# A change to a kernel

A Trainium2 kernel in raw Bass. Each change is traced through the code before it is run; then its result is given, and at the end why.

## The inputs

The reference program's inputs, by name, type and shape:

~~~text
dense_ctx: float32 [512, 16]
ids: int32 [512, 39]
tbl_0: float32 [125000, 16]
tbl_1: float32 [1000, 16]
tbl_2: float32 [1250, 16]
tbl_3: float32 [12500, 16]
tbl_4: float32 [1250, 16]
tbl_5: float32 [1000, 16]
tbl_6: float32 [125000, 16]
tbl_7: float32 [1250, 16]
tbl_8: float32 [1000, 16]
tbl_9: float32 [1000, 16]
tbl_10: float32 [1000, 16]
tbl_11: float32 [12500, 16]
tbl_12: float32 [125000, 16]
tbl_13: float32 [12500, 16]
tbl_14: float32 [1250, 16]
tbl_15: float32 [125000, 16]
tbl_16: float32 [12500, 16]
tbl_17: float32 [1250, 16]
tbl_18: float32 [1250, 16]
tbl_19: float32 [125000, 16]
tbl_20: float32 [1250, 16]
tbl_21: float32 [1250, 16]
tbl_22: float32 [12500, 16]
tbl_23: float32 [1000, 16]
tbl_24: float32 [12500, 16]
tbl_25: float32 [125000, 16]
tbl_26: float32 [1250, 16]
tbl_27: float32 [125000, 16]
tbl_28: float32 [12500, 16]
tbl_29: float32 [125000, 16]
tbl_30: float32 [125000, 16]
tbl_31: float32 [1250, 16]
tbl_32: float32 [1000, 16]
tbl_33: float32 [125000, 16]
tbl_34: float32 [1000, 16]
tbl_35: float32 [125000, 16]
tbl_36: float32 [12500, 16]
tbl_37: float32 [1250, 16]
tbl_38: float32 [12500, 16]
W_top1: float32 [272, 512]
b_top1: float32 [512]
W_top2: float32 [512, 256]
b_top2: float32 [256]
W_top3: float32 [256, 1]
L0_rec_W0: float32 [1521, 128]
L0_rec_W1: float32 [4992, 128]
~~~

## The kernel

This version passes the check below. Parts that the changes do not touch are left out, as marked.

~~~python
from contextlib import ExitStack
import concourse.bass as bass
import concourse.mybir as mybir
import numpy as np
F = 39
D = 16
B = 512
O = 128
P = 128
TILES = B // P
PARTS = 3
R = PARTS * F
PAIRS = F * (F + 1) // 2
PT = 7
REST_T = PT - 1
REST_LO = slice(64, 64 + F)
SELECTS = 3
BASES = ((0, 5, 10, 13, 20), (0, 14, 3, 16, 21), (0, 8, 12, 14, 17))
CHAIN = (1, 3, 0, 2, 4)
LEAD = 2
CH = 512
CB = CH // D
CPT = P // CB
CHUNKS = TILES * CPT
SUBS = CH // P
SB = P // D
GW = F + 1
STEPS = CHUNKS * PT
SPT = CPT * PT
LAG = 5
B_RING = 2
DIRECT = [[1, 4], [], [], []]
WHOLE = 2
Z_LAG = 2
Z_RING = 6
F_RING = 3
RING = LAG + 2
assert RING == PT
LOOK_P = 125
LOOK_CUT = 112
LOOK_MAX = 1250
LOOKS = [19, 19, 10, 10]
LOOK_SPLIT = 9
HALF_B = 5
IDS_GROUP = 4
CUTS = [[19, 34], [26, 33], [22, 31], [22, 31]]
MATCH_RING = [4, 4, 5, 3]
REST_COLS = 192
FREE_FIRST = 8
W1_PIECES = 3
COPY_XI = PT - 1 + LAG
TURN_XI = COPY_XI + 2
REST_XI = TURN_XI + 1
G_AT = [TURN_XI + 4 + 2 * r for r in range(CH // P)]
TURN_A = 1
REST_XT = TURN_A + 1
FILL_A = 4
FILL_B = 3
LAST = STEPS - PT + G_AT[-1] + 1
EMBED_AT = [8, SPT + 2]
SPLIT_AT = [[], [8, 14, 19], [9, 16, 22], [9, 16, 22]]
X_AT = [[], [21, 22], [23, 24], [23, 24]]
A_AT = [0, 24, 25, 25]
B_AT = [0, 25, 26, 26]
S2_AT = SPT - PT + G_AT[-1] + 1
S2_STEPS = [SPT - 2] * (TILES - 2) + [12]
TOP_AT = [64, 92, 113, 120, 121]
MLP_AT = S2_AT + SPT * (TILES - 2) + 16
ZS_AT = [112, 114]
HID1, HID2, DC = 512, 256, 16
H1T, H2T = HID1 // P, HID2 // P
CTX_CHUNK = 6
CTX_AT = 9 * PT
CTX_ROWS = 96
XJ = 2
def direct(s):
    return s % PT in DIRECT[s // (CPT * PT)]
SPLITS = [sum(not direct(q) for q in range(s)) for s in range(STEPS)]
DIRECT_STEPS = [s for s in range(STEPS) if direct(s)]
def chunk_at(s, offset):
    i, rest = divmod(s - offset, PT)
    return i if rest == 0 and 0 <= i < CHUNKS else None
def build(nc, ids, row_numbers, small_tables, tables, order, dense_t, w0_pair, w0_mirror, w1,
          wt1, bt1, wt2, bt2, wt3, select, ident16, ident32, out):
    f32, bf16, f32r, i32, u8 = mybir.dt.float32, mybir.dt.bfloat16, mybir.dt.float32r, mybir.dt.int32, mybir.dt.uint8
    ACT, ALU = mybir.ActivationFunctionType, mybir.AluOpType
    rows_of = [tables[f].shape[0] for f in order]
    small = sum(n <= LOOK_MAX for n in rows_of)
    blocks_of = [n // LOOK_P for n in rows_of[:small]]
    classes = []
    for n in range(small):
        if classes and blocks_of[n] == blocks_of[classes[-1][0]]:
            classes[-1] = (classes[-1][0], n + 1)
        else:
            classes.append((n, n + 1))
    class_blocks = [blocks_of[lo] for lo, hi in classes]
    assert LOOKS[0] == LOOKS[1] == small and classes[0][1] < LOOKS[2] == LOOKS[3] <= LOOK_SPLIT + 1
    look_banks = [(0, LOOK_SPLIT), (LOOK_SPLIT, small)]
    ids_groups = [[(lo, min(lo + IDS_GROUP, n)) for lo in range(0, n, IDS_GROUP)] for n in LOOKS]
    ids_jobs = [(t, j) for j in range(2) for t in range(2)] + [(t, j) for t in range(2) for j in range(2, len(ids_groups[0]))]
    ids_jobs += [(t, j) for t in range(2, TILES) for j in range(len(ids_groups[t]))]
    ids_done = [4, 2 * len(ids_groups[0]), len(ids_jobs), len(ids_jobs)]
    groups = [list(zip([0] + cuts, cuts + [F])) for cuts in CUTS]
    looks = [(0, *classes[0]), (0, *classes[1]), (2, *classes[0]), (2, classes[1][0], LOOKS[2])]
    look_class = [0, 1, 0, 1]
    look_blocks = [class_blocks[k] for k in look_class]
    first_match = [sum(look_blocks[:j]) for j in range(len(looks) + 1)]
    split_no = {}
    for bt in range(TILES):
        for k in range(len(groups[bt])):
            split_no[bt, k] = len(split_no)
    ctx = ExitStack()
    with ctx:
        def sb(name, shape, dt=f32):
            return ctx.enter_context(nc.sbuf_tensor(name, shape, dt))
        def bank(name):
            return ctx.enter_context(nc.psum_tensor(name, [P, 512], f32))
        def sem(name):
            return ctx.enter_context(nc.semaphore(name))
        ids_sb = sb("ids_sb", [P, TILES, F], i32)
        feat = sb("feat", [P, 2, F * D])
# ... lines 122 to 132 left out
        id32 = sb("id32", [P, P])
        z = sb("z", [P, Z_RING, CH])
        z_hi = sb("z_hi", [P, RING, CH], f32r)
        z_lo = sb("z_lo", [P, RING, CH], f32r)
        w0p = sb("w0p", [P, PT, O])
        w0m = sb("w0m", [P, PT, O])
# ... lines 139 to 162 left out
        GATE = [0, 3 * P, B]
        early = GATE[1]
        zs_hi, zs_lo = ([w[:, k, 0:early] for k in range(2)] for w in (z_hi, z_lo))
        wt1_lo = [z_lo[:, k, :] for k in (PT - 1, 2)]
        wt2_hi, wt2_lo = (w[:, k:k + 2, :].rearrange("p k c -> p (k c)").rearrange("p (k h) -> p k h", h=HID2)
                          for w, k in ((z_hi, 2), (z_lo, 3)))
        w0_halves = [w[:, :, :].rearrange("p t o -> p (t o)")[:, k * early:(k + 1) * early] for w in (w0_hi, w0_lo) for k in range(2)]
        h1_hi = [z_hi[:, 4, 0:early], z_hi[:, 5, 0:early], z_hi[:, 6, 0:early], w0_halves[0]]
        h1_lo = [z_lo[:, 5, 0:early], w0_halves[1], w0_halves[2], w0_halves[3]]
        y_sb = sb("y_sb", [1, B])
        numbers = sb("numbers", [P, sum(class_blocks) + 2])
        pad = sb("pad", [P, REST_COLS])
        g_mem = g[:, :, :, :].rearrange("p s m b -> p (s m b)")
# ... lines 176 to 179 left out
        def lodge(home, size):
            at = taken.get(home, 0)
            taken[home] = at + size
            assert at + size <= homes[home].shape[1]
            return homes[home][:, at:at + size]
        table, table_top, table_bytes = [], [], []
        for (lo, hi), c in zip(classes, class_blocks):
# ... lines 187 to 209 left out
        ids_banks = [turn_bank, xi_bank, g_bank, s2_bank]
        looked_banks = [b_bank, l1_bank, [g_bank], [s2_bank]]
        ids_in = sem("ids_in")
        turner_in = sem("turner_in")
        numbers_in = sem("numbers_in")
        table_in = [sem(f"table_in{k}") for k in range(len(classes))]
        table_split = sem("table_split")
        ids_cast = sem("ids_cast")
        ids_rest = sem("ids_rest")
        ids_turned = sem("ids_turned")
        ids_taken = sem("ids_taken")
        matched = sem("matched")
        looked_up = sem("looked_up")
        embedded = sem("embedded")
        consts_in = sem("consts_in")
        w0_in = sem("w0_in")
        w1_in = sem("w1_in")
        mlp_in = sem("mlp_in")
        gathered = {key: sem(f"gathered{key[0]}_{key[1]}") for key in split_no}
        ctx_zeroed = sem("ctx_zeroed")
        ctx_in = sem("ctx_in")
        ctx_rounded = sem("ctx_rounded")
        ctx_split = sem("ctx_split")
        zero_src = sem("zero_src")
        rested = sem("rested")
        rest1 = sem("rest1")
        rest2 = sem("rest2")
        kept = sem("kept")
        turn_filled = [sem(f"turn_filled{k}") for k in range(4)]
        turn_taken = [sem(f"turn_taken{k}") for k in range(4)]
        chunk0_taken = sem("chunk0_taken")
        xt_hi_done = sem("xt_hi_done")
        w0_summed = sem("w0_summed")
        w0_rounded = sem("w0_rounded")
        w0_split = sem("w0_split")
        zeroed = sem("zeroed")
        ones_set = sem("ones_set")
        selected = sem("selected")
        product = sem("product")
        rounded = sem("rounded")
        remainder = sem("remainder")
        l1_used = sem("l1_used")
        xi_copied = sem("xi_copied")
        xit_hi_done = sem("xit_hi_done")
        diag_in = [sem(f"diag_in{j}") for j in range(2)]
        g_summed = sem("g_summed")
        g_copied = sem("g_copied")
        s2_done = sem("s2_done")
        z_copied = sem("z_copied")
        top_rounded = sem("top_rounded")
        top_split = sem("top_split")
        zs_rounded = sem("zs_rounded")
        zs_split = sem("zs_split")
        h1_rounded = sem("h1_rounded")
        h1_split = sem("h1_split")
        mlp_mm = sem("mlp_mm")
        mlp_act = sem("mlp_act")
        y_copied = sem("y_copied")
        y_out = sem("y_out")
        block = ctx.enter_context(nc.Block())
        fills = [[("x", 0, 0)], [("x", 0, 1)], [("a", 0, 0)], [("b", 0, 0)]]
        for s in range(LAST):
            bt, v = divmod(s, SPT)
            if (i := chunk_at(s, TURN_A)) is not None:
                fills[0].append(("xt", i, 0))
            if bt + 1 < TILES:
                for k, at in enumerate(X_AT[bt + 1]):
                    if v == at:
                        fills[k].append(("x", bt + 1, k))
            if (i := chunk_at(s, TURN_XI)) is not None:
                fills[1].append(("xi", i, 0))
            if (i := chunk_at(s, FILL_B)) is not None and (i + 1) % CPT:
                fills[1].append(("b", i + 1, 0))
            if (i := chunk_at(s, FILL_A)) is not None and (i + 1) % CPT:
                fills[0].append(("a", i + 1, 0))
            if bt + 1 < TILES and v == A_AT[bt + 1]:
                fills[0].append(("a", CPT * (bt + 1), 0))
            if bt + 1 < TILES and v == B_AT[bt + 1]:
                fills[1].append(("b", CPT * (bt + 1), 0))
        fill = {job: (k, n) for k, jobs in enumerate(fills) for n, job in enumerate(jobs)}
        def after(sems, *job):
            k, n = fill[job]
            return sems[k], n + 1
        MLP_MM = H1T + H2T + 1
        mlp_bank = [*b_bank, l1_bank[0], s2_bank, *b_bank]
        @block.gpsimd
        def _(pool):
            pool.wait_ge(ids_in, 16)
            sent, fills_done = 0, 0
            for bt in range(TILES):
                if bt >= 2:
                    pool.wait_ge(*after(turn_filled, "x", bt - 2, XJ - 1))
                for k, (lo, hi) in enumerate(groups[bt]):
                    for n in range(max(lo, LOOKS[bt]), hi):
                        if bt == 0 and sent >= FREE_FIRST:
                            pool.wait_ge(looked_up, sent - FREE_FIRST + 1)
                        if bt:
                            fills_done += 1
                            nc.gpsimd.memset(pad[:], 0.0).then_inc(rested, 1)
                            pool.wait_ge(rested, fills_done)
                        nc.gpsimd.indirect_dma_start(
                            feat[:, bt % 2, n * D:(n + 1) * D], None, tables[order[n]],
                            bass.IndirectOffsetOnAxis(ids_sb[:, bt, order[n]:order[n] + 1], 0)
                        ).then_inc(gathered[bt, k], 16)
                        sent += 1
        @block.sync
        def _(sp):
            def bring_table(k):
                for lo, hi in ((0, LOOK_CUT), (LOOK_CUT, LOOK_P)):
                    sp.dma_start(table[k][lo:hi, 0, :], small_tables[k][lo:hi, :]).then_inc(table_in[k], 16)
            sp.dma_start(ids_sb[:], ids).then_inc(ids_in, 16)
            sp.dma_start(id16[:], ident16).then_inc(turner_in, 16)
            sp.dma_start(numbers[:], row_numbers).then_inc(numbers_in, 16)
            bring_table(0)
            for k in range(1, len(classes)):
                bring_table(k)
            sp.dma_start(id32[:], ident32).then_inc(consts_in, 16)
            sp.dma_start(sel[:], select).then_inc(consts_in, 16)
            sp.dma_start(w0p[:], w0_pair.rearrange("t p o -> p t o")).then_inc(w0_in, 16)
            sp.dma_start(w0m[:], w0_mirror.rearrange("t p o -> p t o")).then_inc(w0_in, 16)
            sp.wait_ge(zeroed, 4)
            sp.wait_ge(ones_set, 2)
            for i in range(CHUNKS):
                sp.wait_ge(*after(turn_taken, "xt", i, 0))
                if i >= 2:
                    sp.wait_ge(g_summed, SUBS * (i - 1))
                for b in range(SB):
                    sp.dma_start(diag[b * D:(b + 1) * D, i % 2, :, :, b, :].bitcast(f32),
                                 xt[b * D:(b + 1) * D, i % 2, :, :, :].bitcast(f32)).then_inc(diag_in[i % 2], 16)
                if i == CTX_CHUNK:
                    sp.wait_ge(ctx_zeroed, 1)
                    for lo in range(0, CTX_ROWS, 32):
                        sp.dma_start(ctx_whole[lo:lo + DC, 0, :], dense_t).then_inc(ctx_in, 16)
                        sp.dma_start(ctx_whole[lo:lo + DC, 1, :], wt1[2 * P:2 * P + DC, :]).then_inc(ctx_in, 16)
                if i < W1_PIECES:
                    if i == 0:
                        sp.wait_ge(looked_up, first_match[-1])
                    m = slice(i * F // W1_PIECES, (i + 1) * F // W1_PIECES)
                    sp.dma_start(w1_sb[:, m, :], w1.rearrange("(m n) o -> n m o", n=O)[:, m, :]).then_inc(w1_in, 16)
                if i == W1_PIECES:
                    sp.dma_start(wt1_sb[:], wt1[0:2 * P, :].rearrange("(k p) h -> p k h", p=P)).then_inc(mlp_in, 16)
                    sp.dma_start(wt2_sb[:], wt2.rearrange("(k p) h -> p k h", p=P)).then_inc(mlp_in, 16)
                    sp.dma_start(wt3_sb[:], wt3).then_inc(mlp_in, 16)
                    sp.dma_start(bt1_sb[:], bt1).then_inc(mlp_in, 16)
                    sp.dma_start(bt2_sb[:], bt2).then_inc(mlp_in, 16)
            sp.wait_ge(y_copied, 2)
            sp.dma_start(out.rearrange("b o -> o b"), y_sb[:]).then_inc(y_out, 16)
            sp.wait_ge(y_out, 16)
        @block.scalar
        def _(act):
            def take_x(bt, k, first=0, signal=None):
                end = CB if signal else P
                act.wait_ge(*after(turn_filled, "x", bt, k))
                nc.scalar.activation(
                    xs[:, bt % 2, first:end, k * D // XJ:(k + 1) * D // XJ],
                    turn_banks[k][0:R, :].bitcast(bf16).rearrange("p (d b) -> p b d", b=P)[:, first:end, :],
                    ACT.Copy).then_inc(signal or turn_taken[k], 1)
            def take_factor(name, i):
                act.wait_ge(*after(turn_filled, name, i, 0))
                if i >= F_RING:
                    act.wait_ge(product, PT * (i - F_RING + 1))
                k = fill[name, i, 0][0]
                nc.scalar.activation(factors[:, i % F_RING, "ab".index(name), :], turn_banks[k][:],
                                     ACT.Copy).then_inc(turn_taken[k], 1)
            def take_xt(i):
                act.wait_ge(*after(turn_filled, "xt", i, 0))
                if i >= 2:
                    act.wait_ge(diag_in[i % 2], 16 * SB * (i // 2))
                nc.scalar.activation(xt[:, i % 2, 0, :, 0:F],
                                     turn_bank[:, 0:SUBS * GW].rearrange("p (s m) -> p s m", m=GW)[:, :, 0:F],
                                     ACT.Copy).then_inc(xt_hi_done, 1)
            def take_ids(job):
                t, j = ids_jobs[job]
                lo, hi = ids_groups[t][j]
                act.wait_ge(ids_turned, job + 1)
                k = next(k for k, look in enumerate(looks) if look[0] <= t < look[0] + 2 and look[1] <= lo < look[2])
                nc.scalar.activation(ids16[k][:, t - looks[k][0], lo - looks[k][1]:hi - looks[k][1], :],
                                     ids_banks[job % len(ids_banks)][0:LOOK_P, 0:(hi - lo) * P].rearrange(
                                         "p (n b) -> p n b", b=P),
                                     ACT.Copy).then_inc(ids_taken, 1)
            def split_table(k, first, end):
                act.wait_ge(table_in[k], 32)
                nc.scalar.activation(table_top[k][:, 1:PARTS, :, first:end, :, 1].rearrange("p k n c d -> p k n (c d)"),
                                     table_bytes[k][:, 0:2, :, first * D:end * D], ACT.Copy).then_inc(table_split, 1)
            def embed(t):
                if t < 2:
                    act.wait_ge(looked_up, first_match[2])
                    banks = look_banks
                else:
                    act.wait_ge(looked_up, first_match[-1])
                    banks = [(0, LOOKS[t])]
# ... lines 401 to 407 left out
            def keep_top(bt, k):
                lo, hi = groups[bt][k]
                if lo < LOOKS[bt]:
                    act.wait_ge(embedded, (2, 4, 5, 6)[bt])
                if hi > LOOKS[bt]:
                    act.wait_ge(gathered[bt, k], 16 * (hi - max(lo, LOOKS[bt])))
                if bt:
                    act.wait_ge(*after(turn_filled, "x", bt - 1, XJ - 1))
                nc.scalar.activation(parts[:, :, 0, lo:hi], feat_top[:, bt % 2, lo:hi, :, 1].rearrange("p m d -> p d m"),
                                     ACT.Copy).then_inc(kept, 1)
            def keep_next(bt, k):
                lo, hi = groups[bt][k]
                act.wait_ge(rest1, split_no[bt, k] + 1)
                nc.scalar.activation(parts[:, :, 1, lo:hi], rest_top[:, lo:hi, :, 1].rearrange("p m d -> p d m"),
                                     ACT.Copy).then_inc(kept, 1)
# ... lines 423 to 434 left out
            def zero_diag(i):
                for h in range(2):
                    nc.scalar.activation(diag[:, i, h, :, :, :].rearrange("p s b m -> p s (b m)"),
                                         z1[:, 0:SB * GW].unsqueeze(1).broadcast_to([P, SUBS, SB * GW]),
                                         ACT.Copy).then_inc(zeroed, 1)
# ... lines 440 to 454 left out
            def round_z(s):
                if direct(s):
                    return
                at = SPLITS[s] % Z_RING
                act.wait_ge(product, s + 1)
                if s >= RING:
                    act.wait_ge(l1_used, s - RING + 1)
                nc.scalar.activation(z_hi[:, s % RING, :], z[:, at, :], ACT.Copy).then_inc(rounded, 1)
            def take_g(j):
                bt, block = divmod(j, CPT * SUBS)
                act.wait_ge(g_summed, j + 1)
                if bt >= 2 and block == 0:
                    act.wait_ge(s2_done, bt - 1)
                    act.wait_ge(z_copied, 2 * (bt - 1))
                nc.scalar.activation(g[:, bt % 2, :, block * SB:(block + 1) * SB],
                                     g_bank[:, 0:SB * GW].rearrange("p (b m) -> p m b", m=GW),
                                     ACT.Copy).then_inc(g_copied, 1)
            def take_xi(i):
                act.wait_ge(l1_used, PT * (i + 1))
                if i:
                    act.wait_ge(*after(turn_filled, "xi", i - 1, 0))
                nc.scalar.activation(xi[:], l1_bank[i % 2][:], ACT.Copy).then_inc(xi_copied, 1)
            def round_xit(i):
                act.wait_ge(*after(turn_filled, "xi", i, 0))
                if i >= 2:
                    act.wait_ge(g_summed, SUBS * (i - 1))
                nc.scalar.activation(xit_hi[:, i % 2, :], xi_bank[:], ACT.Copy).then_inc(xit_hi_done, 1)
            def relu(m, k):
                lo, hi = GATE[m:m + 2]
                if m == 0 and k == 0:
                    act.wait_ge(mlp_in, 16 * 5)
                    act.wait_ge(s2_done, TILES - 1)
                act.wait_ge(mlp_mm, MLP_MM * m + k + 1)
                h, bias, j = (h1, bt1_sb, k) if k < H1T else (h2, bt2_sb, k - H1T)
                nc.scalar.activation(h[:, j, lo:hi], mlp_bank[k][:, 0:hi - lo], ACT.Relu,
                                     bias=bias[:, j:j + 1]).then_inc(mlp_act, 1)
            for s in range(LAST):
                bt, v = divmod(s, SPT)
                if s == CTX_AT:
                    act.wait_ge(ctx_in, 16 * 6)
                    nc.scalar.activation(dt_sb[:], ctx_whole[:, 0, :], ACT.Copy).then_inc(ctx_rounded, 1)
                    nc.scalar.activation(wt1c_sb[:], ctx_whole[:, 1, :], ACT.Copy).then_inc(ctx_rounded, 1)
                if s < STEPS:
                    round_z(s)
                for t, at in zip((2, 3), EMBED_AT):
# ... lines 500 to 510 left out
                for j, (at, part) in enumerate(zip(ZS_AT, whole)):
                    if s == at:
                        act.wait_ge(z_copied, 2 * (TILES - 2) + 1 + j)
                        act.wait_ge(l1_used, STEPS - PT + 1 + j)
                        nc.scalar.activation(zs_hi[j], part[:, 0:early], ACT.Copy).then_inc(zs_rounded, 1)
                if s == TOP_AT[3]:
                    act.wait_ge(l1_used, STEPS - PT + 4)
                    nc.scalar.activation(wt2_hi, wt2_sb[:], ACT.Copy).then_inc(top_rounded, 1)
                for r, at in enumerate(G_AT):
                    if (i := chunk_at(s, at)) is not None:
                        take_g(SUBS * i + r)
                if (i := chunk_at(s, COPY_XI)) is not None:
                    take_xi(i)
                if (i := chunk_at(s, TURN_XI)) is not None:
                    round_xit(i)
                if (i := chunk_at(s, TURN_A)) is not None:
                    take_xt(i)
                if (i := chunk_at(s, FILL_B)) is not None and (i + 1) % CPT:
                    take_factor("b", i + 1)
                if (i := chunk_at(s, FILL_A)) is not None and (i + 1) % CPT:
                    take_factor("a", i + 1)
                if bt + 1 < TILES:
# ... lines 533 to 537 left out
                    if v == B_AT[bt + 1]:
                        take_factor("b", CPT * (bt + 1))
                if s >= MLP_AT and (s - MLP_AT) % 2 == 0 and (s - MLP_AT) // 2 < H1T + H2T:
                    k = (s - MLP_AT) // 2
                    if k == 0:
                        act.wait_ge(l1_used, STEPS)
                    relu(0, k)
                    if k < H1T:
# ... lines 546 to 550 left out
        def _(dve):
            def rest_hi(bt, k):
                lo, hi = groups[bt][k]
                cols = slice(lo * D, hi * D)
                if lo < LOOKS[bt]:
                    dve.wait_ge(embedded, (2, 4, 5, 6)[bt])
                if hi > LOOKS[bt]:
                    dve.wait_ge(gathered[bt, k], 16 * (hi - max(lo, LOOKS[bt])))
                if bt:
                    dve.wait_ge(rest2, split_no[bt - 1, len(groups[bt - 1]) - 1] + 1)
                    dve.wait_ge(kept, 2 * split_no[bt, 0])
                top = feat_top[:, bt % 2, lo:hi, :, 1].rearrange("p m d -> p (m d)")
                nc.vector.tensor_sub(rest[:, cols], feat[:, bt % 2, cols], top).then_inc(rest1, 1)
            def rest_mid(bt, k):
                lo, hi = groups[bt][k]
                dve.wait_ge(rest1, split_no[bt, k] + 1)
                if bt:
                    dve.wait_ge(*after(turn_filled, "x", bt - 1, XJ - 1))
                nc.vector.tensor_sub(parts[:, :, 2, lo:hi],
                                     rest[:, lo * D:hi * D].rearrange("p (m d) -> p d m", d=D),
                                     rest_top[:, lo:hi, :, 1].rearrange("p m d -> p d m")).then_inc(rest2, 1)
# ... lines 572 to 574 left out
            def match(k, first, end):
                t, lo, hi = looks[k]
                first_number = sum(class_blocks[:look_class[k]])
                for c in range(first, end):
                    if c == 0:
                        dve.wait_ge(ids_taken, ids_done[k])
                    if k >= 2 and c == 0:
                        dve.wait_ge(looked_up, first_match[2])
                    if c >= MATCH_RING[k]:
# ... lines 584 to 588 left out
            def split_w0():
                dve.wait_ge(w0_rounded, 1)
                nc.vector.tensor_sub(w0_lo[:], w0p[:], w0_hi[:].bitcast(f32)).then_inc(w0_summed, 1)
                high, low = (numbers[:, k:k + 1] for k in (sum(class_blocks), sum(class_blocks) + 1))
                nc.vector.tensor_scalar(w0_rest[:], w0_hi[:, REST_T, :].bitcast(f32), high, None,
                                        ALU.mult).then_inc(w0_split, 1)
                dve.wait_ge(w0_summed, 2)
                dve.wait_ge(w0_split, 1)
                nc.vector.scalar_tensor_tensor(w0_rest[:], w0_lo[:, REST_T, :].bitcast(f32), low, w0_rest[:].bitcast(f32),
                                               ALU.mult, ALU.add).then_inc(w0_split, 1)
            dve.wait_ge(ids_cast, 1)
            nc.vector.tensor_sub(ids_f[:, 1, :], ids_f[:, 0, :],
                                 ids_top[:, 0, :, :, 1].rearrange("p t f -> p (t f)")).then_inc(ids_rest, 1)
            dve.wait_ge(numbers_in, 16)
            for k in range(len(looks)):
                match(k, 0, look_blocks[k])
                if k == 1:
                    dve.wait_ge(w0_in, 32)
                    nc.vector.tensor_add(w0p[:], w0p[:], w0m[:]).then_inc(w0_summed, 1)
            for k in range(len(groups[0])):
                rest_hi(0, k)
                rest_mid(0, k)
            def take_x(first, end, signal):
                dve.wait_ge(*after(turn_filled, "x", 0, 1))
                nc.vector.tensor_copy(
                    xs[:, 0, first:end, D // XJ:D],
                    turn_banks[1][0:R, :].bitcast(bf16).rearrange("p (d b) -> p b d", b=P)[:, first:end, :]
                ).then_inc(signal, 1)
            split_w0()
            take_x(0, CB, chunk0_taken)
            dve.wait_ge(*after(turn_filled, "b", 0, 0))
            nc.vector.tensor_copy(factors[:, 0, 1, :], b_bank[1][:]).then_inc(turn_taken[3], 1)
            def multiply(s):
                i, u = divmod(s, PT)
                if direct(s):
                    number = s - SPLITS[s]
                    if number == 0:
                        dve.wait_ge(zeroed, 4)
                    if number >= WHOLE:
                        dve.wait_ge(l1_used, DIRECT_STEPS[number - WHOLE] + 1)
                    target = whole[number % WHOLE][:]
                else:
                    if SPLITS[s] >= Z_RING:
                        dve.wait_ge(remainder, SPLITS[s] - Z_RING + 1)
                        dve.wait_ge(rounded, SPLITS[s] - Z_RING + 1)
                    target = z[:, SPLITS[s] % Z_RING, :]
                k, j = u % 2, u // 2
                if u < 2:
                    dve.wait_ge(*after(turn_taken, "ab"[u], i, 0))
                one = factors[:, i % F_RING, k, :]
                if u == REST_T:
                    other = one
                else:
                    dve.wait_ge(selected, SELECTS * i + j + 1)
                    other = b_bank[(SELECTS * i + j) % B_RING][:]
                nc.vector.tensor_tensor(target, one, other, ALU.mult).then_inc(product, 1)
            def rest_z(s):
                if direct(s):
                    return
                dve.wait_ge(rounded, SPLITS[s] + 1)
                if s >= RING:
                    dve.wait_ge(l1_used, s - RING + 1)
                low, rows = (z_lo, slice(0, P)) if s % PT != REST_T else (z_hi, REST_LO)
                nc.vector.tensor_sub(low[rows, s % RING, :], z[rows, SPLITS[s] % Z_RING, :],
                                     z_hi[rows, s % RING, :].bitcast(f32)).then_inc(remainder, 1)
            def rest_xit(i):
                dve.wait_ge(xit_hi_done, i + 1)
                if i >= 2:
                    dve.wait_ge(g_summed, SUBS * (i - 1))
                nc.vector.tensor_sub(xit_lo[:, i % 2, :], xi_bank[:],
                                     xit_hi[:, i % 2, :].bitcast(f32)).then_inc(turn_taken[1], 1)
            def rest_xt(i):
                dve.wait_ge(xt_hi_done, i + 1)
                if i >= 2:
                    dve.wait_ge(diag_in[i % 2], 16 * SB * (i // 2))
                nc.vector.tensor_sub(xt[:, i % 2, 1, :, 0:F],
                                     turn_bank[:, 0:SUBS * GW].rearrange("p (s m) -> p s m", m=GW)[:, :, 0:F],
                                     xt[:, i % 2, 0, :, 0:F].bitcast(f32)).then_inc(turn_taken[0], 1)
            def copy_pooled(bt):
                dve.wait_ge(g_copied, CPT * SUBS * (bt + 1))
                nc.vector.tensor_copy(z1[:, bt * P:(bt + 1) * P], g[:, bt % 2, F, :]).then_inc(z_copied, 1)
            def copy_z(bt):
                dve.wait_ge(s2_done, bt + 1)
                nc.vector.tensor_copy(z2[:, bt * P:(bt + 1) * P], s2_bank[:, 0:P]).then_inc(z_copied, 1)
            for s in range(LAST):
                bt, v = divmod(s, SPT)
                if s < STEPS:
                    multiply(s)
                if s == 0:
                    take_x(CB, P, turn_taken[1])
                if s == CTX_CHUNK * PT:
                    nc.vector.memset(ctx_whole[:], 0.0).then_inc(ctx_zeroed, 1)
                if s == CTX_AT + 1:
                    dve.wait_ge(ctx_rounded, 2)
                    for j, (part, lo) in enumerate([(dt_sb, 32), (wt1c_sb, 64)]):
                        nc.vector.tensor_sub(part[lo:lo + 32, :], ctx_whole[lo:lo + 32, j, :],
                                             part[lo:lo + 32, :].bitcast(f32)).then_inc(ctx_split, 1)
                if Z_LAG <= s < STEPS + Z_LAG:
                    rest_z(s - Z_LAG)
                if (i := chunk_at(s, REST_XI)) is not None:
                    rest_xit(i)
                if (i := chunk_at(s, REST_XT)) is not None:
                    rest_xt(i)
                if bt + 1 < TILES:
# ... lines 693 to 697 left out
                for j, at in enumerate(TOP_AT[1:3]):
                    if s == at:
                        dve.wait_ge(top_rounded, 1)
                        if j:
                            dve.wait_ge(l1_used, STEPS - PT + 3)
                        nc.vector.tensor_sub(wt1_lo[j], wt1_sb[:, j, :], wt1_hi[:, j, :].bitcast(f32)).then_inc(top_split, 1)
                if s == TOP_AT[4]:
                    dve.wait_ge(top_rounded, 2)
                    dve.wait_ge(l1_used, STEPS - PT + 5)
                    nc.vector.tensor_sub(wt2_lo, wt2_sb[:], wt2_hi.bitcast(f32)).then_inc(top_split, 1)
                for j, (at, part) in enumerate(zip(ZS_AT, whole)):
                    if s == at:
                        dve.wait_ge(zs_rounded, j + 1)
                        nc.vector.tensor_sub(zs_lo[j], part[:, 0:early], zs_hi[j].bitcast(f32)).then_inc(zs_split, 1)
                if s >= MLP_AT and (s - MLP_AT) % 2 == 0 and (s - MLP_AT) // 2 < H1T:
                    k = (s - MLP_AT) // 2
                    dve.wait_ge(h1_rounded, k + 1)
                    nc.vector.tensor_sub(h1_lo[k], h1[:, k, 0:early], h1_hi[k].bitcast(f32)).then_inc(h1_split, 1)
                tile, k = divmod(s - S2_AT, SPT)
                if 0 <= tile < TILES - 1 and k == 1:
                    copy_pooled(tile)
                if 0 <= tile < TILES - 1 and k == S2_STEPS[tile]:
                    copy_z(tile)
            copy_pooled(TILES - 1)
# ... lines 722 to 727 left out
        def _(pe):
            def turn_ids(job):
                t, j = ids_jobs[job]
                lo, hi = ids_groups[t][j]
                if job >= len(ids_banks):
                    pe.wait_ge(ids_taken, job - len(ids_banks) + 1)
                for n in range(lo, hi):
                    for h in range(2):
                        last = nc.tensor.matmul(ids_banks[job % len(ids_banks)][0:LOOK_P, (n - lo) * P:(n - lo + 1) * P],
                                                ids_top[:, h, t, order[n]:order[n] + 1, 1].broadcast_to([P, LOOK_P]),
                                                id16[:], start=h == 0, stop=h == 1)
                last.then_inc(ids_turned, 1)
            def look_up(k, first, end):
                t0, lo, hi = looks[k]
                for c in range(first, end):
                    pe.wait_ge(matched, first_match[k] + c + 1)
                    for t in range(t0, t0 + 2):
                        banks = look_banks if t < 2 else [(0, LOOKS[t])]
                        for n in range(lo, hi):
                            bank = next(j for j, b in enumerate(banks) if b[0] <= n < b[1])
                            at = (n - banks[bank][0]) * PARTS * D
                            last = nc.tensor.matmul(looked_banks[t][bank][:, at:at + PARTS * D],
                                                    one_hot[k][c % MATCH_RING[k]][:, t - t0, n - lo, :],
                                                    table_top[look_class[k]][:, :, n - lo, c, :, 1],
                                                    start=(t, bank) not in opened,
                                                    stop=c == look_blocks[k] - 1 and n == banks[bank][1] - 1)
                            opened.add((t, bank))
                    last.then_inc(looked_up, 1)
            def turn_free(*job):
                k, n = fill[job]
                if n:
                    pe.wait_ge(turn_taken[k], n)
            def turn_x(bt, k):
                turn_free("x", bt, k)
                if k == 0:
                    pe.wait_ge(rest2, split_no[bt, len(groups[bt]) - 1] + 1)
                    pe.wait_ge(kept, 2 * (split_no[bt, len(groups[bt]) - 1] + 1))
                bank16 = turn_banks[k][:, :].bitcast(bf16)
                for j in range(D // XJ):
                    last = nc.tensor.transpose(bank16[0:R, j * P:(j + 1) * P],
                                               parts[:, k * D // XJ + j, :, :].rearrange("p k m -> p (k m)"),
                                               id16[:])
                last.then_inc(turn_filled[fill["x", bt, k][0]], 1)
            def features_there(i):
                bt, c = divmod(i, CPT)
                if i == 0:
                    pe.wait_ge(chunk0_taken, XJ)
                elif c == 0 or i == 1:
                    for k in range(XJ):
                        pe.wait_ge(*after(turn_taken, "x", bt, k))
            def columns(bt, c):
                return xs[:, bt % 2, c * CB:(c + 1) * CB, :].rearrange("p b d -> p (b d)")
            def fill_factor(name, i):
                turn_free(name, i, 0)
                features_there(i)
                k = fill[name, i, 0][0]
                nc.tensor.matmul(turn_banks[k][:], sel[:, SELECTS + "ab".index(name), :], columns(i // CPT, i % CPT),
                                 start=True, stop=True).then_inc(turn_filled[k], 1)
            def turn_a(i):
                turn_free("xt", i, 0)
                pe.wait_ge(*after(turn_taken, "a", i, 0))
                for r in range(SUBS):
                    last = nc.tensor.transpose(turn_bank[:, r * GW:(r + 1) * GW],
                                               factors[0:GW, i % F_RING, 0, r * P:(r + 1) * P],
                                               id32[0:GW, 0:GW])
                last.then_inc(turn_filled[fill["xt", i, 0][0]], 1)
            def select(i, j):
                q = SELECTS * i + j
                if j == 0:
                    features_there(i)
                if q >= B_RING:
                    before, number = divmod(q - B_RING, SELECTS)
                    pe.wait_ge(product, PT * before + 2 * number + 2)
                elif q == 1:
                    pe.wait_ge(*after(turn_taken, "b", 0, 0))
                nc.tensor.matmul(b_bank[q % B_RING][:], sel[:, j, :], columns(*divmod(i, CPT)),
                                 start=True, stop=True).then_inc(selected, 1)
            def layer1(s):
                i, u = divmod(s, PT)
                bank, t = l1_bank[i % 2], s % RING
                if s == 0:
                    pe.wait_ge(w0_split, 2)
                if direct(s):
                    pe.wait_ge(product, s + 1)
                else:
                    pe.wait_ge(remainder, SPLITS[s] + 1)
                if u == 0 and i >= 2:
                    pe.wait_ge(xi_copied, i - 1)
                if direct(s):
                    nc.tensor.matmul(bank[:], w0p[:, t, :], whole[(s - SPLITS[s]) % WHOLE][:],
                                     start=u == 0, stop=False).then_inc(l1_used, 1)
                elif u == REST_T:
                    nc.tensor.matmul(bank[:], w0_rest[:], z_hi[:, t, :], start=False, stop=True).then_inc(l1_used, 1)
                else:
                    nc.tensor.matmul(bank[:], w0_hi[:, t, :], z_hi[:, t, :], start=u == 0, stop=False)
                    nc.tensor.matmul(bank[:], w0_hi[:, t, :], z_lo[:, t, :], start=False, stop=False)
                    nc.tensor.matmul(bank[:], w0_lo[:, t, :], z_hi[:, t, :],
                                     start=False, stop=False).then_inc(l1_used, 1)
            def turn_xi(i):
                pe.wait_ge(xi_copied, i + 1)
                turn_free("xi", i, 0)
                for r in range(SUBS):
                    last = nc.tensor.transpose(xi_bank[:, r * P:(r + 1) * P], xi[:, r * P:(r + 1) * P], id32[:])
                last.then_inc(turn_filled[fill["xi", i, 0][0]], 1)
            def g_block(j):
                i, r = divmod(j, SUBS)
                if r == 0:
                    pe.wait_ge(*after(turn_taken, "xi", i, 0))
                    pe.wait_ge(diag_in[i % 2], 16 * SB * (i // 2 + 1))
                if j:
                    pe.wait_ge(g_copied, j)
                else:
                    pe.wait_ge(embedded, 5)
                x_hi, x_lo = (diag[:, i % 2, h, r, :, :].rearrange("p b m -> p (b m)") for h in range(2))
                y_hi, y_lo = (w[:, i % 2, r * P:(r + 1) * P] for w in (xit_hi, xit_lo))
                o = g_bank[:, 0:SB * GW]
                nc.tensor.matmul(o, y_hi, x_hi, start=True, stop=False)
                nc.tensor.matmul(o, y_hi, x_lo, start=False, stop=False)
                nc.tensor.matmul(o, y_lo, x_hi, start=False, stop=True).then_inc(g_summed, 1)
            def layer2(bt, first, end):
                if first == end:
                    return
                if first == 0:
                    if bt == 0:
                        pe.wait_ge(w1_in, 16 * W1_PIECES)
                        pe.wait_ge(embedded, 6)
                    pe.wait_ge(g_copied, CPT * SUBS * (bt + 1))
# ... lines 855 to 861 left out
            def split_mlp1(k):
                o = mlp_bank[k][:, 0:early]
                h = slice(k * P, (k + 1) * P)
                nc.tensor.matmul(o, wt1c_sb[:, h], dt_sb[:, 0:early], start=True, stop=False)
                for j in range(2):
                    nc.tensor.matmul(o, wt1_hi[:, j, h], zs_hi[j], start=False, stop=False)
                    nc.tensor.matmul(o, wt1_hi[:, j, h], zs_lo[j], start=False, stop=False)
                    last = nc.tensor.matmul(o, wt1_lo[j][:, h], zs_hi[j], start=False, stop=j == 1)
                last.then_inc(mlp_mm, 1)
            def split_mlp2(k):
                o = mlp_bank[H1T + k][:, 0:early]
                h = slice(k * P, (k + 1) * P)
                for kk in range(H1T):
                    if k == 0:
                        if kk == 0:
                            pe.wait_ge(top_split, 3)
                        pe.wait_ge(h1_split, kk + 1)
                    nc.tensor.matmul(o, wt2_hi[:, kk, h], h1_hi[kk], start=kk == 0, stop=False)
                    nc.tensor.matmul(o, wt2_hi[:, kk, h], h1_lo[kk], start=False, stop=False)
                    last = nc.tensor.matmul(o, wt2_lo[:, kk, h], h1_hi[kk], start=False, stop=kk == H1T - 1)
                last.then_inc(mlp_mm, 1)
            def mlp1(m, k, first=True, second=True):
                lo, hi = GATE[m:m + 2]
                o = mlp_bank[k][:, 0:hi - lo]
                h = slice(k * P, (k + 1) * P)
                if first:
                    if m:
                        pe.wait_ge(mlp_act, (H1T + H2T))
                    nc.tensor.matmul(o, wt1c_sb[:, h], dt_sb[:, lo:hi], start=True, stop=False)
                    nc.tensor.matmul(o, wt1_sb[:, 0, h], z1[:, lo:hi], start=False, stop=False)
                if second:
                    nc.tensor.matmul(o, wt1_sb[:, 1, h], z2[:, lo:hi], start=False, stop=True).then_inc(mlp_mm, 1)
            def mlp2(m, k):
                lo, hi = GATE[m:m + 2]
                for kk in range(H1T):
                    if k == 0:
                        pe.wait_ge(mlp_act, (H1T + H2T) * m + kk + 1)
                    last = nc.tensor.matmul(mlp_bank[H1T + k][:, 0:hi - lo], wt2_sb[:, kk, k * P:(k + 1) * P],
                                            h1[:, kk, lo:hi], start=kk == 0, stop=kk == H1T - 1)
                last.then_inc(mlp_mm, 1)
            def mlp3(m):
                lo, hi = GATE[m:m + 2]
                if m:
                    pe.wait_ge(y_copied, 1)
                for k in range(H2T):
                    pe.wait_ge(mlp_act, (H1T + H2T) * m + H1T + k + 1)
                    last = nc.tensor.matmul(l1_bank[1][0:1, lo:hi], wt3_sb[:, k:k + 1], h2[:, k, lo:hi],
                                            start=k == 0, stop=k == H2T - 1)
                last.then_inc(mlp_mm, 1)
# ... lines 911 to 939 left out
            for s in range(LAST):
                bt, v = divmod(s, SPT)
                i, u = divmod(s + LEAD, PT)
                if i < CHUNKS and u in (0, 2, 4):
                    select(i, u // 2)
                if (i := chunk_at(s, TURN_A)) is not None:
                    turn_a(i)
                if bt + 1 < TILES:
                    for k, at in enumerate(X_AT[bt + 1]):
                        if v == at:
                            turn_x(bt + 1, k)
                if (i := chunk_at(s, TURN_XI)) is not None:
                    turn_xi(i)
                for r, at in enumerate(G_AT):
                    if (i := chunk_at(s, at)) is not None:
                        g_block(SUBS * i + r)
                tile, k = divmod(s - S2_AT, SPT)
                if 0 <= tile < TILES - 1 and k < S2_STEPS[tile]:
                    layer2(tile, F * k // S2_STEPS[tile], F * (k + 1) // S2_STEPS[tile])
                if (i := chunk_at(s, FILL_B)) is not None and (i + 1) % CPT:
                    fill_factor("b", i + 1)
                if (i := chunk_at(s, FILL_A)) is not None and (i + 1) % CPT:
                    fill_factor("a", i + 1)
                if LAG <= s < STEPS + LAG:
                    layer1(s - LAG)
                if bt + 1 < TILES and v == A_AT[bt + 1]:
                    fill_factor("a", CPT * (bt + 1))
                if bt + 1 < TILES and v == B_AT[bt + 1]:
                    fill_factor("b", CPT * (bt + 1))
                if s >= MLP_AT and (s - MLP_AT) % 2 == 0 and (s - MLP_AT) // 2 < H1T + H2T:
                    k = (s - MLP_AT) // 2
                    if k == 0:
# ... lines 972 to 975 left out
                    if k < H1T:
                        split_mlp1(k)
                    else:
                        split_mlp2(k - H1T)
            mlp3(0)
# ... lines 981 to 992 left out
def _factors():
    rows = [None] * P
    base_at = [list(range(F)), [*range(F, REST_LO.start), *range(REST_LO.stop, P)], list(range(REST_LO.start, REST_LO.stop))]
    second = np.zeros(P, bool)
    for k, base in enumerate(BASES):
        for n, p in zip(range(F), base_at[k]):
            rows[p] = [(n + x) % F for x in base]
            second[p] = k == 1
    for n, p in zip(range(0, F, 4), base_at[1][F:]):
        rows[p] = [(n + x) % F for x in CHAIN]
    factors = np.full((SELECTS + 2, P), -1)
    pairs = np.full((PT, P, 2), -1)
    seen = set()
    for p in range(P):
        if rows[p] is None:
            continue
        factors[SELECTS:, p], factors[0:SELECTS, p] = rows[p][0:2], rows[p][2:]
        for t in range(REST_T):
            item = tuple(sorted((rows[p][t % 2], rows[p][2 + t // 2])))
            if item not in seen:
                seen.add(item)
                pairs[t, p] = item
    for at in base_at:
        for n, p in zip(range(F), at):
            assert rows[p][0] == n
            pairs[REST_T, p] = n, n
    assert len(seen) + F == PAIRS and all(n < m for n, m in seen)
    return factors, pairs, second
def _selections(factors):
    s = np.zeros((R, SELECTS + 2, P), np.float32)
    for q in range(SELECTS + 2):
        for p in range(P):
            if factors[q, p] >= 0:
                s[factors[q, p]::F, q, p] = 1.0
    return s
def kernel(**inputs):
    import concourse.bacc as bacc
    import ml_dtypes
    from concourse.bass_utils import run_bass_kernel_spmd
    a = {k: np.asarray(v) for k, v in inputs.items()}
    rows = [a[f"tbl_{f}"].shape[0] for f in range(F)]
    order = sorted(range(F), key=lambda f: rows[f])
    factors, pairs, second = _factors()
    w0 = a["L0_rec_W0"]
    w0_pair = np.zeros((PT, P, O), w0.dtype)
    w0_mirror = np.zeros((PT, P, O), w0.dtype)
    for t, p in zip(*np.nonzero(pairs[:, :, 1] >= 0)):
        n, m = (order[x] for x in pairs[t, p])
        w0_pair[t, p] = w0[n * F + m]
        if n != m:
            w0_mirror[t, p] = w0[m * F + n]
    small = [n for n in sorted(rows) if n <= LOOK_MAX]
    assert all(n % LOOK_P == 0 for n in small)
    blocks = sorted({n // LOOK_P for n in small})
    row_numbers = np.zeros((P, sum(blocks) + 2), np.float32)
    row_numbers[0:LOOK_P, 0:sum(blocks)] = np.concatenate(
        [np.arange(LOOK_P * c).reshape(LOOK_P, c) for c in blocks], axis=1)
    row_numbers[:, sum(blocks)], row_numbers[:, sum(blocks) + 1] = ~second, second
    arrays = {
        "ids": np.ascontiguousarray(a["ids"].reshape(TILES, P, F).transpose(1, 0, 2)),
# ... lines 1053 to 1066 left out
    for k, c in enumerate(blocks):
        arrays[f"small_{k}"] = np.concatenate([a[f"tbl_{f}"].reshape(LOOK_P, c * D) for f in order
                                               if rows[f] == LOOK_P * c], axis=1)
    arrays.update({f"tbl_{f}": a[f"tbl_{f}"] for f in range(F)})
    nc = bacc.Bacc("TRN2", target_bir_lowering=False, num_devices=1)
    aps = {k: nc.dram_tensor(k, v.shape, mybir.dt.from_np(v.dtype), kind="ExternalInput").ap()
# ... lines 1073 to 1075 left out
    out = nc.dram_tensor("y", (B, 1), mybir.dt.float32, kind="ExternalOutput").ap()
    build(nc, tables=tables, small_tables=small_tables, order=order, out=out, **aps)
    return run_bass_kernel_spmd(nc, [arrays], core_ids=[0]).results[0]["y"]
~~~

## The check

Each version is built for the chip and then run in the instruction-level simulator with its race detector on. The run must end, and the outputs must be finite and agree with the reference within bounds. A version can fail by a data race, a semaphore race, a deadlock, NaN or inf, wrong values, a read of memory that it has not written, or a refusal by the build. The simulator fills memory that was never written with NaN and refuses most reads of bytes that still belong to an earlier tile. The race detector takes semaphore waits and drains, with what follows from them, as order. Queue order serves between TensorE's matmuls and transposes, except in the row-tile case below; on another engine it does not order a compute instruction's write after an earlier compute instruction's read, whatever the distance. It also counts as data races, when nothing orders them, two engines on one PSUM bank and 32-partition quadrant, reads included; two matmuls from different row tiles of one tiling mode into one bank and quadrant; and two Pool instructions in which different Q7 cores both read or both write the same 16 partitions, the cores being counted from each operand's start partition. A wait on an engine's compute instruction covers its earlier compute instructions. Most reads of SBUF or PSUM bytes last written under another tensor's name are refused, padding included.

## Change 1, to the kernel above

~~~diff
--- before.py
+++ after.py
@@ -30,6 +30,8 @@
 LAG = 5
 B_RING = 2
 DIRECT = [[1, 4], [], [], []]
+POOL_FROM = 12
+POOL_STEPS = (2, 6)
 WHOLE = 2
 Z_LAG = 2
 Z_RING = 6
@@ -77,6 +79,10 @@
     return s % PT in DIRECT[s // (CPT * PT)]
 SPLITS = [sum(not direct(q) for q in range(s)) for s in range(STEPS)]
 DIRECT_STEPS = [s for s in range(STEPS) if direct(s)]
+def on_pool(s):
+    return s // PT >= POOL_FROM and s % PT in POOL_STEPS
+RESTED = {s: sum(not direct(q) and on_pool(q) == on_pool(s) for q in range(s)) for s in range(STEPS)}
+STEP_OF = [s for s in range(STEPS) if not direct(s)]
 def chunk_at(s, offset):
     i, rest = divmod(s - offset, PT)
     return i if rest == 0 and 0 <= i < CHUNKS else None
@@ -248,6 +254,7 @@
         product = sem("product")
         rounded = sem("rounded")
         remainder = sem("remainder")
+        pool_remainder = sem("pool_remainder")
         l1_used = sem("l1_used")
         xi_copied = sem("xi_copied")
         xit_hi_done = sem("xit_hi_done")
@@ -287,6 +294,8 @@
             if bt + 1 < TILES and v == B_AT[bt + 1]:
                 fills[1].append(("b", CPT * (bt + 1), 0))
         fill = {job: (k, n) for k, jobs in enumerate(fills) for n, job in enumerate(jobs)}
+        def remainder_of(s):
+            return pool_remainder if on_pool(s) else remainder, RESTED[s] + 1
         def after(sems, *job):
             k, n = fill[job]
             return sems[k], n + 1
@@ -312,6 +321,15 @@
                             bass.IndirectOffsetOnAxis(ids_sb[:, bt, order[n]:order[n] + 1], 0)
                         ).then_inc(gathered[bt, k], 16)
                         sent += 1
+            for s in range(POOL_FROM * PT, STEPS):
+                if on_pool(s):
+                    pool.wait_ge(rounded, SPLITS[s] + 1)
+                    pool.wait_ge(l1_used, s - RING + 1)
+                    if RESTED[s]:
+                        pool.wait_ge(pool_remainder, RESTED[s])
+                    low, rows = (z_lo, slice(0, P)) if s % PT != REST_T else (z_hi, REST_LO)
+                    nc.gpsimd.tensor_sub(low[rows, s % RING, :], z[rows, SPLITS[s] % Z_RING, :],
+                                         z_hi[rows, s % RING, :].bitcast(f32)).then_inc(pool_remainder, 1)
         @block.sync
         def _(sp):
             def bring_table(k):
@@ -629,7 +647,7 @@
                     target = whole[number % WHOLE][:]
                 else:
                     if SPLITS[s] >= Z_RING:
-                        dve.wait_ge(remainder, SPLITS[s] - Z_RING + 1)
+                        dve.wait_ge(*remainder_of(STEP_OF[SPLITS[s] - Z_RING]))
                         dve.wait_ge(rounded, SPLITS[s] - Z_RING + 1)
                     target = z[:, SPLITS[s] % Z_RING, :]
                 k, j = u % 2, u // 2
@@ -643,7 +661,7 @@
                     other = b_bank[(SELECTS * i + j) % B_RING][:]
                 nc.vector.tensor_tensor(target, one, other, ALU.mult).then_inc(product, 1)
             def rest_z(s):
-                if direct(s):
+                if direct(s) or on_pool(s):
                     return
                 dve.wait_ge(rounded, SPLITS[s] + 1)
                 if s >= RING:
@@ -810,7 +828,7 @@
                 if direct(s):
                     pe.wait_ge(product, s + 1)
                 else:
-                    pe.wait_ge(remainder, SPLITS[s] + 1)
+                    pe.wait_ge(*remainder_of(s))
                 if u == 0 and i >= 2:
                     pe.wait_ge(xi_copied, i - 1)
                 if direct(s):
~~~

### Trace

1. Hunks in order.
- Constants: `POOL_FROM = 12`, `POOL_STEPS = (2, 6)`.
- Helpers: `on_pool(s)`, `RESTED` (how many earlier split steps the same engine rests) and `STEP_OF` (the step number of each split).
- Semaphore: one new name, `pool_remainder`.
- `remainder_of(s)`: picks a semaphore and a target.
- Pool block: after the gathers, a loop of `tensor_sub` on `z`, `z_hi`, `z_lo`, with waits on `rounded`, `l1_used`, `pool_remainder`.
- `multiply`: its wait on `remainder` becomes `remainder_of(STEP_OF[...])`.
- `rest_z`: returns early on Pool steps.
- `layer1`: its wait becomes `remainder_of(s)`.

2. The numbers. `CB` = 512/16 = 32, `CPT` = 4, `CHUNKS` = 16, `STEPS` = 112, `SPT` = 28. Tile 0 has direct steps u = 1 and 4 in four chunks, so 8 in all; hence `SPLITS[s]` = s − 8 for s ≥ 28, with 104 splits. Pool steps are 86, 90, 93, 97, 100, 104, 107, 111. Their `RESTED` is 0 to 7. For step 87, `RESTED` is 79 − 1 = 78, which is the number of DVE rests before it. For step 110 it is 102 − 7 = 95, and the target is 96. DVE rests 104 − 8 = 96 steps, and 110 is the last of them. The counts close for both semaphores.

3. Does `remainder_of` parse as intended? `return pool_remainder if on_pool(s) else remainder, RESTED[s] + 1` is a tuple whose first item is the conditional. It is unpacked by `*` in both callers. Each semaphore has one incrementing engine, so no target can be met by a mix of increments.

4. Is the new reader of `z` ordered after its writer? For s = 86, `pool.wait_ge(rounded, 79)`. ACT's 79th round is step 86, and it ran after `act.wait_ge(product, s + 1)`, i.e. 87. So DVE's product and ACT's `z_hi` both precede the Pool read by semaphore. For s = 111 the targets are `rounded` 104 and `product` 112, the last of each. The bytes of `z` and `z_hi` are read under the names that wrote them.

5. Is the slot that Pool writes free? Step 86 writes `z_lo[:, 2, :]`, last read by layer1(79). The wait is `l1_used` ≥ 80, which that step's last matmul supplies. Step 90 writes rows 64 to 102 of `z_hi[:, 6, :]`, last read by layer1(83). Its wait is 84. ACT wrote the same bytes for step 90 before incrementing `rounded`, so the write-after-write is ordered too.

6. Does the next writer wait for Pool? ACT's round of step 93 writes `z_hi[:, 2, :]`, which Pool read for step 86. ACT waits `l1_used` ≥ 87, layer1(86), which waited `pool_remainder` ≥ 1. The chain Pool, PE, ACT is by waits throughout. Step 97 over step 90 goes through `l1_used` 91 and `pool_remainder` 2 in the same way.

7. Is reuse of `z` covered, now that one count no longer covers every earlier rest? The slot is `SPLITS[s] % 6`, and its previous user is split `SPLITS[s] - 6`. At s = 92 the split is 84, the previous is 78, and `STEP_OF[78]` = 86: DVE waits `pool_remainder` ≥ 1 and `rounded` ≥ 79. At s = 93 the previous step is 87, and `remainder` ≥ 79 is DVE's rest of 87. At s = 110 it is 104, giving `pool_remainder` ≥ 6. Only the exact earlier user of that slot matters, and it is the one named.

8. Does layer1 read complete operands? For u = 2 it reads `z_hi` and `z_lo`; `pool_remainder` covers `z_lo`, and Pool's wait on `rounded` carries `z_hi`. For u = 6 it reads all of `z_hi[:, 6, :]`: ACT's rows come through that same wait, rows 64 to 102 through Pool itself.

9. Can the Q7 cores collide? Steps with u = 2 start at partition 0; steps with u = 6 start at 64, with 39 partitions. Counted from the start partition, core 0 serves 64–79 in one and core 4 in the other. The Trainium skill's page "GPSIMD Engine Reference" warns that consecutive Pool instructions are no barrier between cores. From step 90 on, `pool.wait_ge(pool_remainder, RESTED[s])` requires the full completion of the preceding subtraction, e.g. 1 for step 90 and 7 for step 111. Step 86 has no such wait, but the instruction before is a memset of `pad` from partition 0, the same core map, and `pool.wait_ge(rested, fills_done)` follows every memset. All Pool pairs are closed.

10. Is the instruction legal on Pool? All operands are SBUF, never PSUM. Both inputs are read as fp32 and start at the same partition as the output, 0 or 64; the free size is 512 in each. The output is f32r, the dtype that DVE's form wrote. The Trainium skill does not say whether Pool's write to f32r differs. The in-place u = 6 form reads and writes the same elements at the same address, each core on its own partitions.

11. Can it wedge? Pool reaches the loop after the gathers of tile 3, whose front wait is the fill of x for tile 1, at step 22. Each later memset waits only on its own Pool semaphore. Then step 86 needs round 86 and layer1(79), and layer1(79) sits at PE step 84 and needs a DVE rest. DVE first depends on Pool at s = 92, and PE first at layer1(86), step 91. Pool step 93 needs `l1_used` 87, i.e. layer1(86), after `pool_remainder` 1, already given. For 111: `l1_used` 105 needs layer1(104), whose Pool rest is earlier in the queue. Every edge points to an earlier step.

12. Do the tail aliases still hold? `wt1_lo[1]` is `z_lo[:, 2, :]`, written at s = 113 after `l1_used` ≥ 108, layer1(107), which follows Pool's rest of 107. `wt2_hi` covers `z_hi` slots 2 and 3, after 109. `wt2_lo` uses `z_lo` slots 3 and 4, which Pool never touches. `h1_hi[2]` is `z_hi[:, 6, :]`; `relu` at `MLP_AT` follows `act.wait_ge(l1_used, STEPS)`, and layer1(111) waited `pool_remainder` ≥ 8. `wt1_lo[0]` is `z_lo[:, 6, :]`, which no rest writes, since u = 6 goes to `z_hi`.

13. What went with the DVE rests that moved? They carried waits on `rounded` and `l1_used` on DVE's queue. DVE's own later rests restate their own targets, `multiply` keeps its `rounded` wait, and the tail writes name theirs. Some lines around the aliases and the end of the engine blocks are left out, so a further wait on `remainder` there cannot be checked. One semaphore is added, and no memory.

14. Weighing. No printed line opens a fault. The riskiest new access is Pool's subtraction on partitions 64 to 102 between full-height ones; `pool.wait_ge(pool_remainder, RESTED[s])` orders the cores, and `remainder_of(s)` in `layer1` orders the readers. Residual doubt lies with f32r output on Pool and the unprinted lines. The forecast is that the version runs to its end with correct values.

Verdict before the run: it passes the check (chance of passing: 82 in 100).

### Result

The version passed the check. It also gave the right result on a Trainium2 chip.

## Why change 1 passed

A near version failed with a data race:

~~~text
RaceCondition: Serialization hazard (Pool instruction with Q7 core 4 reading SBUF partitions 64-79 then Pool instruction with Q7 core 0 reading SBUF partitions 64-79): the earlier instruction is Pool instruction #182 and engine Pool is only synchronized with Pool instructions through #179 when the current instruction issues; two Q7 cores both reading, or both writing, the same 16 SBUF partitions at the same time can corrupt data and hang the Pool engine (seen on trn2 hardware). Make the Pool engine wait for the earlier instruction's completion before it issues the current one.
Earlier instruction:
[cut]
~~~

From that version to this one:

~~~diff
--- before.py
+++ after.py
@@ -326,4 +326,6 @@
                     pool.wait_ge(rounded, SPLITS[s] + 1)
                     pool.wait_ge(l1_used, s - RING + 1)
+                    if RESTED[s]:
+                        pool.wait_ge(pool_remainder, RESTED[s])
                     low, rows = (z_lo, slice(0, P)) if s % PT != REST_T else (z_hi, REST_LO)
                     nc.gpsimd.tensor_sub(low[rows, s % RING, :], z[rows, SPLITS[s] % Z_RING, :],
~~~

The easiest place to break is the sequence of Pool subtractions. Steps 86, 93, 100 and 107 start at partition 0; steps 90, 97, 104 and 111 use `REST_LO`, which starts at 64. The rule in the message, that two Q7 cores must not both read the same 16 partitions at once, decides the case. Counted from the operand's start, partitions 64–79 belong to core 4 in the first kind and core 0 in the second, exactly the message's pair.

The near version lacks `pool.wait_ge(pool_remainder, RESTED[s])`. Its remaining waits do not cover the neighbour. For step 90, `rounded` ≥ 83 is ACT's round of step 90 itself, which follows from no Pool subtraction, and `l1_used` ≥ 84 is layer1(83), which waits on `remainder`, before PE's first wait on `pool_remainder` in layer1(86). The message names instruction #182 but no step; the first pair, 86 then 90, is likely. With the line, step 90 waits for 1 and step 111 for 7, so each subtraction follows the previous one's completion.

The rest holds by code: `remainder_of` gives each reader and each reuser of a `z` slot the semaphore of the engine that did that rest. Whether the near version harms a chip is not shown here; the message calls the hazard seen on trn2 hardware.

The trace in hindsight. The forecast was right. Step 9 decided it: it derived cores 0 and 4 on partitions 64–79 and named the line that closes the pair.

Step 9 has one false detail: "the instruction before is a memset of `pad`". The instruction before step 86 is the last `nc.gpsimd.indirect_dma_start`; the memset is the last compute instruction, and `pool.wait_ge(rested, fills_done)` stands between memset and gather. The closure survives.

The result settles the doubt of step 10 about f32r output on Pool, in the simulator and, by the chip run, there too. Step 13 left open waits in unprinted lines; step 12 relied on printed waits, though some writes into the aliased slots are not printed. The pass shows no fault there.

To carry over. When work moves to Pool and its instructions start at different partitions, map Q7 cores from each operand's start and check that, between any two instructions in which different cores both read or both write the same 16 partitions, Pool has a wait from which the earlier one's completion follows, or a drain; waits on other engines' work may reach back too short a way.
